# A change to a kernel

A Trainium2 kernel in raw Bass. Each change is traced through the code before it is run; then its result is given, and at the end why.

## The inputs

The reference program's inputs, by name, type and shape:

~~~text
x: float32 [128, 128, 384]
adj: float32 [128, 128, 128]
L0_gnn_Wl: float32 [2, 384, 384]
L0_gnn_bl: float32 [2, 384]
L0_gnn_Ws: float32 [2, 384, 384]
L0_gnn_bs: float32 [2, 384]
L0_gnn_Wr: float32 [2, 384, 384]
L0_gnn_br: float32 [2, 384]
L0_gnn_ln_w: float32 [2, 384]
L0_gnn_ln_b: float32 [2, 384]
L0_ffn_enc_w: float32 [384, 64]
L0_ffn_enc_b: float32 [64]
L0_ffn_sw_w: float32 [64, 8]
L0_ffn_sw_b: float32 [8]
L0_ffn_w1: float32 [8, 384, 64]
L0_ffn_b1: float32 [8, 64]
L0_ffn_w2: float32 [8, 64, 384]
L0_ffn_b2: float32 [8, 384]
~~~

## The kernel

This version passes the check below. Parts that the changes do not touch are left out, as marked.

~~~python
from contextlib import ExitStack
import numpy as np
import concourse.bass as bass
from concourse import mybir
F32 = mybir.dt.float32
F32R = mybir.dt.float32r
I32 = mybir.dt.int32
U32 = mybir.dt.uint32
ALU = mybir.AluOpType
ACT = mybir.ActivationFunctionType
AX_X = mybir.AxisListType.X
P = 128
# ... lines 13 to 18 left out
def build(nc, x, adj, Wl, bl, Ws, bs, Wr, br, ln_w, ln_b,
          enc_w, enc_b, sw_w, sw_b, w1, b1, w2, b2, out):
    B, S, D = x.shape
    L = Wl.shape[0]
    C = D // P
    E, _, R = w1.shape
# ... lines 25 to 31 left out
    SCALE, SHIFT, PROB, ID = D, D + 1, D + 2, D + 3
# ... lines 33 to 38 left out
    with ctx:
        def sb(name, shape, dt=F32, where=ctx):
            return where.enter_context(nc.sbuf_tensor(name, shape, dt))
        def sem(name):
            return ctx.enter_context(nc.semaphore(name))
        def per_layer(name):
            return [sem(f"{name}{l}") for l in range(L)]
        buckets = nc.dram_tensor("buckets", [TAIL + TILE, WORDS], F32, kind="Internal").ap()
        bank = [ctx.enter_context(nc.psum_tensor(f"bank{k}", [P, 512], F32)) for k in range(8)]
        ident = sb("ident", [P, P])
        ident_r = sb("ident_r", [P, P], F32R)
# ... lines 50 to 57 left out
        wt_in = [sem(f"wt_in{l}") for l in range(L)]
        zeroed, ident_made, ident_r_made = sem("zeroed"), sem("ident_made"), sem("ident_r_made")
        filled, route_consts_made = sem("filled"), sem("route_consts_made")
        wT_done, wT_hi_made, wT_lo_made = sem("wT_done"), sem("wT_hi_made"), sem("wT_lo_made")
# ... lines 62 to 64 left out
        w2_cleared, w2_high_made, w2_spare_made, w2_low_made = map(sem, (
            "w2_cleared", "w2_high_made", "w2_spare_made", "w2_low_made"))
        scattered = [sem(f"scattered{k}") for k in range(RING)]
        pads_made, pads_stored = sem("pads_made"), sem("pads_stored")
        ids_made, pads_cleared, row_consts = sem("ids_made"), sem("pads_cleared"), sem("row_consts")
# ... lines 70 to 78 stand in the diff
                return [sb(f"{name}{k}", shape, dt, gnn_ctx) for k in range(n)]
            stage = sb("stage", [P, 3, L, C, D], F32, gnn_ctx)
            x_in = ring_sb(2, "x_in", [P, D])
            x_res = sb("x_res", [P, D], F32, gnn_ctx)
            tail_out = sb("tail_out", [P, D], F32, gnn_ctx)
            adj_in = ring_sb(ADJS, "adj_in", [P, P])
# ... lines 85 to 92 stand in the diff
            deltaT_hi = sb("deltaT_hi", [P, 2 * P], F32R, gnn_ctx)
            deltaT_lo = sb("deltaT_lo", [P, 2 * P], F32R, gnn_ctx)
# ... lines 95 to 101 left out
            row_max, neg_max, exp_sum, sum_all, sum_own, denom, denom_sq, var_e, out_scale = (
                ring_sb(2, n, [P, 1]) for n in ("row_max", "neg_max", "exp_sum", "sum_all", "sum_own", "denom", "denom_sq",
                                                "var_e", "out_scale"))
            bn = ring_sb(2, "bn", [P, 6])
            mv = ring_sb(2, "mv", [P, 2])
# ... lines 107 to 125 left out
            earlier = sb("earlier", [P, P], F32, gnn_ctx)
# ... lines 127 to 152 left out
            x1_bn_done, x1_stats_done, x1_eps_added, x1_rstd_done, x1_scale_ready = map(sem, (
                "x1_bn_done", "x1_stats_done", "x1_eps_added", "x1_rstd_done", "x1_scale_ready"))
            x1T_done, x1Thi_ready, x1Tlo_ready, logits_done, rows_taken, logits_turned, logits_read = map(sem, (
                "x1T_done", "x1Thi_ready", "x1Tlo_ready", "logits_done", "rows_taken", "logits_turned", "logits_read"))
            sums_built = sem("sums_built")
            neg_ready, lowest_done, below_ready, odds_ready, odds_sum_done, prob_ready = map(sem, (
                "neg_ready", "lowest_done", "below_ready", "odds_ready", "odds_sum_done", "prob_ready"))
            key_done, best_done, one_hot_ready = map(sem, ("key_done", "best_done", "one_hot_ready"))
            carried, first_added, second_added, third_added, counts_ready = map(sem, (
                "carried", "first_added", "second_added", "third_added", "counts_ready"))
            places_done, placed_done, dest_done, ids_done, ids_moved, dest_ready = map(sem, (
                "places_done", "placed_done", "dest_done", "ids_done", "ids_moved", "dest_ready"))
            table, table_done, table_turned = map(sem, ("table", "table_done", "table_turned"))
            bias_loaded = sem("bias_loaded")
# ... lines 167 to 174 stand in the diff
                "uphi_ready", "downhi_ready", "uplo_ready", "downlo_ready"))
# ... lines 176 to 192 stand in the diff
            logits_of = turned_bank[:, P:P + BATCH * E]
            places_of = score_bank[:, 2 * P + BATCH * E:2 * P + 2 * BATCH * E]
            ends_of = score_bank[:, 2 * P + 2 * BATCH * E:2 * P + 2 * BATCH * E + E]
            rows_of = score_bank[0:1, 2 * P + 3 * BATCH * E:2 * P + 3 * BATCH * E + TILES]
            experts_of = score_bank[0:1, 2 * P + 3 * BATCH * E + TILES:2 * P + 3 * BATCH * E + 2 * TILES]
            twice_of = hT_bank[:, 0:TILES]
            route_parts = setup_bank[:, C * P:C * P + (C + 1) * E]
            weight_banks = (bank[4], bank[5], bank[6])
            LAG = 2
            UNITS = L * B
            FIRST, LAST = LAG + 1 + 3 * RING, B - 2 - ADJS
            assert RING % ADJS == 0 and FIRST % 2 == 1
            TURN_LAG, LOGIT_LAG, CHOICE_LAG, PLACE_LAG, SCATTER_LAG = LAG + 2, LAG + 3, LAG + 4, LAG + 5, LAG + 6
# ... lines 206 to 234 left out
            def later(n):
                return not isinstance(n, int) or n > 0
# ... lines 237 to 252 left out
            def passed(i):
                return min(UNITS, UNITS - (B + LAG - i)) if isinstance(i, int) and i >= B else 0
# ... lines 255 to 261 left out
            def w2_turn_before(i, half):
# ... lines 263 to 268 stand in the diff
                    def load_x(s, k):
                        if not isinstance(s, int) or s > 1:
                            sp.wait_ge(h0_ready, s - 1)
                        sp.dma_start(x_in[k][:], x[s, :, :]).then_inc(x_loaded[k], 16)
                    def load_adj(s, k):
                        if not isinstance(s, int) or s >= ADJS:
                            sp.wait_ge(delta_ready, place(s - ADJS, 1) + 1)
                        sp.dma_start(adj_in[k][:], adj[s, :, :]).then_inc(adj_loaded[k], 16)
                    def load_residual(s):
                        if later(s):
                            sp.wait_ge(x1_ready, s)
                        sp.dma_start(x_res[:], x[s, :, :]).then_inc(xres_loaded, 16)
# ... lines 281 to 290 left out
                    for l in range(L):
# ... lines 292 to 299 stand in the diff
                        sp.dma_start(b1_col[half * R:(half + 1) * R, :], b1.rearrange("e r -> r e"),
                                     allow_slow_non_contiguous=True).then_inc(const_in, 16)
                    load_x(2, 0)
                    def first_steps(i, key):
                        step(i, key)
                        if isinstance(i, int) and i == PAD_STEP:
                            sp.wait_ge(pads_made, 1)
                            for row in [e * CAP for e in range(E)] + [TAIL]:
                                sp.dma_start(buckets[row:row + TILE, :].rearrange("(p t) w -> p t w", t=T), pads[:]
                                             ).then_inc(pads_stored, 16)
                        if isinstance(i, int) and i == 0:
                            sp.wait_ge(wT_done, 3 * L * C)
                            raw_top, raw_bottom = w2_top[:].bitcast(F32), w2_bottom[:].bitcast(F32)
                            by_row = w2.rearrange("e r d -> r e d")
                            for c in range(C):
                                sp.dma_start(w1_all[:, :, c, :], w1[:, c * P:(c + 1) * P, :].rearrange("e p r -> p e r")
                                             ).then_inc(ffn_in, 16)
                            for half in range(2):
                                sp.dma_start(raw_top[half * R:(half + 1) * R, :, :], by_row).then_inc(ffn_in, 16)
                            sp.dma_start(raw_bottom[0:R, :, :], by_row).then_inc(ffn_in, 16)
                            sp.wait_ge(w2_cleared, 1)
                            for row in (HIGH, LOW):
                                sp.dma_start(raw_bottom[row:row + 1, :, :], b2.rearrange("(o e) d -> o e d", o=1)
                                             ).then_inc(ffn_in, 16)
                    steps(sp, first_steps)
                @block.tensor
                def _(pe):
                    def turn_h(v, n):
# ... lines 328 to 332 left out
                        if later(n):
                            pe.wait_ge(hThi_ready, n)
                        rows = h0 if l == 0 else h1[key % 2]
# ... lines 336 to 362 stand in the diff
                    def project_right(u, n, k):
                        pe.wait_ge(rightseed_ready, n + 1)
                        project(right_bank[:, 0:D], u[1], 2, k).then_inc(right_done, 1)
                    def turn_delta(n):
                        pe.wait_ge(delta_ready, n + 1)
                        if isinstance(n, int) and n == 1:
                            pe.wait_ge(route_made, 1)
                        if later(n):
                            pe.wait_ge(deltaTlo_ready, n)
                        pe.transpose(turned_bank[:, TURNED], delta[:], ident[:]).then_inc(deltaT_done, 1)
                    def aggregate(n, k):
                        o = ctx_banks[k][:, 0:D]
# ... lines 375 to 388 left out
                        pe.matmul(o, down_lo, right_hi[:], start=False, stop=True, skip_group_check=True
                                  ).then_inc(ctx_done, 1)
# ... lines 391 to 397 left out
                    def turn_x1_last(s, k, n):
                        pe.wait_ge(hThi_ready, n)
                        if later(s):
                            pe.wait_ge(rows_taken, s)
                        pe.transpose(hT_bank[:, TURNED_X1_LAST], rows[:, k, 2 * P:3 * P], ident[:]).then_inc(x1T_done, 1)
                    def score_bank_free(n, u):
                        if u or n == UNITS:
                            pe.wait_ge(delta_ready, n + 1 if u else n)
                        else:
                            pe.wait_ge(exp_done, n + 1)
                    def logits(s, k, n):
                        pe.wait_ge(x1Thi_ready, s + 1)
                        pe.wait_ge(x1Tlo_ready, s + 1)
                        pe.wait_ge(hThi_ready, n)
# ... lines 412 to 414 left out
                        for c in range(C):
                            last = pe.matmul(logit_rows_of[0:E, :], route_pair[:, c, 0:E], x1T_lo[:, c * P:(c + 1) * P],
                                             start=False, stop=(c == C - 1), skip_group_check=True)
                        last.then_inc(logits_done, 1)
# ... lines 419 to 436 left out
                    def make_router():
                        pe.wait_ge(const_in, 16 * CONST_LOADS)
                        for c in range(C):
                            last = pe.transpose(setup_bank[0:R, c * P:(c + 1) * P], enc_in[:, c, :], ident[:])
                        last.then_inc(encT_done, 1)
# ... lines 442 to 447 left out
                    def turn_weights(l):
                        pe.wait_ge(wt_in[l], 16 * 3)
                        for m in range(3):
                            for dc in range(C):
                                n = (l * 3 + m) * C + dc
                                if n >= 3:
                                    pe.wait_ge(wT_lo_made, n - 2)
                                for oc in range(C):
                                    last = pe.transpose(weight_banks[n % 3][:, oc * P:(oc + 1) * P],
                                                        stage[:, m, l, oc, dc * P:(dc + 1) * P], ident[:])
                                last.then_inc(wT_done, 1)
                    def open_banks():
# ... lines 460 to 468 stand in the diff
                            if u:
# ... lines 470 to 472 left out
                            turning = half == 1 and sample(i, key, TURN_LAG)
# ... lines 474 to 476 left out
                            if routed:
                                logits(*routed, n + 2 if t else UNITS)
                            if counted:
                                places(*counted, n, u)
                            if turning:
                                turn_x1_first(*turning, n)
                            if scored:
                                turn_logits(*scored, n)
                            if u:
                                turn_delta(n)
                            if t:
                                turn_h(t, n + 2)
# ... lines 489 to 496 stand in the diff
                                make_router()
# ... lines 498 to 500 left out
                    for l in range(L):
# ... lines 502 to 509 stand in the diff
                    pe.matmul(ends_of, ones[:], counts[(B // BATCH - 1) % 2][:, BATCH, :], start=True, stop=True
# ... lines 511 to 517 left out
                              ).then_inc(table_turned, 1)
                @block.scalar
# ... lines 520 to 526 stand in the diff
                            act.wait_ge(leftlo_ready, n)
                            act.wait_ge(lefthi_ready, n)
                        act.copy(left_bank[:, 0:D], bias_rep[0][:, u[1], :]).then_inc(leftseed_ready, 1)
                    def seed_right(u, n):
# ... lines 531 to 547 stand in the diff
                        if later(s):
                            act.wait_ge(hT_done, place(s - 1, 0) + 1)
                        act.activation(h0[:], x_in[k][:], ACT.Identity, bias=ln1_shift[:, 0:1],
                                       scale=ln1_scale[:, 0:1]).then_inc(h0_ready, 1)
                    def high_left(n):
                        act.wait_ge(left_done, n + 1)
                        if later(n):
                            act.wait_ge(ctx_done, n)
                        act.copy(left_hi[:], left_bank[:, 0:D]).then_inc(lefthi_ready, 1)
                    def high_right(n):
                        act.wait_ge(right_done, n + 1)
                        act.copy(right_hi[:], right_bank[:, 0:D]).then_inc(righthi_ready, 1)
                    def high_deltaT(n):
                        act.wait_ge(deltaT_done, n + 1)
                        if later(n):
                            act.wait_ge(downhi_ready, n)
                        act.copy(turned_hi[:], turned_bank[:, TURNED]).then_inc(deltaThi_ready, 1)
                    def take_logits(s, k):
# ... lines 566 to 570 left out
                        act.copy(logit_rows[k % BATCH * PART:k % BATCH * PART + 2 * E, :], logit_rows_of
                                 ).then_inc(rows_taken, 1)
                    def copy_hT(n, odd, l, routed):
# ... lines 574 to 587 stand in the diff
                    def high_x1T(s, n):
                        act.wait_ge(x1T_done, s + 1)
                        act.wait_ge(deltaTlo_ready, n)
                        if later(s):
                            act.wait_ge(logits_done, s)
                        act.copy(x1T_hi[:, 2 * P:3 * P], hT_bank[:, TURNED_X1_LAST])
                        act.copy(x1T_hi[:, 0:2 * P], turned_bank[:, TURNED_X1]).then_inc(x1Thi_ready, 1)
                    def route_odds(s):
# ... lines 596 to 598 left out
                        act.activation(odds[:].rearrange("p t e -> p (t e)"), below[:].rearrange("p t e -> p (t e)"),
                                       ACT.Exp, scale=-1.0).then_inc(odds_ready, BATCH)
                    def split_w2(e, copy):
                        if copy == 0:
# ... lines 603 to 605 left out
                            act.copy(w2_spare_top[e % 2][R:P, :], w2_top[R:P, e, :].bitcast(F32)).then_inc(w2_spare_made, 1)
                        elif copy == 1:
                            act.copy(w2_spare_bottom[e % 2][R:P, :], w2_bottom[R:P, e, :].bitcast(F32)
                                     ).then_inc(w2_spare_made, 1)
                        elif copy == 2:
                            act.copy(w2_top[0:R, e, :], w2_top[0:R, e, :].bitcast(F32))
                        else:
                            act.wait_ge(w2_spare_made, 2 * (e + 1))
                            act.copy(w2_bottom[0:LOW, e, :], w2_bottom[0:LOW, e, :].bitcast(F32)).then_inc(w2_high_made, 1)
                    def high_weights(l):
                        for m in range(3):
# ... lines 617 to 623 stand in the diff
                            finished = half == 1 and sample(i, key, LAG + 1)
                            turned_over = half == 0 and sample(i, key, LOGIT_LAG)
# ... lines 626 to 634 left out
                                high_x1T(turned_over[0], n)
# ... lines 636 to 642 stand in the diff
                                high_left(n)
# ... lines 644 to 657 left out
                    act.dma_start(swb_all[:], sw_b.partition_broadcast(P)).then_inc(const_in, 16)
# ... lines 659 to 661 left out
                    for l in range(L):
                        high_weights(l)
# ... lines 664 to 670 stand in the diff
                    def x_stats(s, k):
                        dve.wait_ge(x_loaded[k], 8 * (s - k) + 16)
                        if later(s):
                            dve.wait_ge(ln1_stats_done, s)
                        dve.bn_stats(ln1_bn[:], x_in[k][:]).then_inc(ln1_bn_done, 1)
                    def x_moments(s):
                        dve.wait_ge(ln1_bn_done, s + 1)
                        if later(s):
                            dve.wait_ge(ln1_scale_ready, s)
# ... lines 680 to 687 stand in the diff
                    def masked_sums(u, n, odd):
                        s, l, key = u
                        dve.wait_ge(exp_done, n + 1)
                        dve.wait_ge(adj_loaded[key % ADJS], 16 // ADJS * (s - key % ADJS) + 16)
                        if later(n):
# ... lines 693 to 696 left out
                        dve.tensor_tensor_reduce(delta[:], score_bank[:, EXPO], adj_in[key % ADJS][:], 1.0, 0.0,
                                                 ALU.mult, ALU.add, sum_all[odd][:]).then_inc(delta_ready, 1)
                        dve.wait_ge(delta_ready, n + 1)
                        dve.tensor_tensor_reduce(diagonal[:], delta[:], ident[:], 1.0, 0.0,
                                                 ALU.mult, ALU.add, sum_own[odd][:]).then_inc(own_ready, 1)
                    def denominator(n, odd):
                        dve.wait_ge(delta_ready, n + 1)
# ... lines 704 to 707 left out
                    def ctx_stats(n, odd):
                        dve.wait_ge(ctx_done, n + 1)
                        dve.bn_stats(bn[odd][:], ctx_banks[odd][:, 0:D]).then_inc(bn_done, 1)
# ... lines 711 to 715 left out
                    def centre(w, n, odd):
                        dve.wait_ge(stats_done, n + 1)
                        o = ctx_banks[odd][:, 0:D]
                        dve.scalar_tensor_tensor(o, o, mv[odd][:, 0:1], gamma[:, w[1], :],
                                                 ALU.subtract, ALU.mult).then_inc(centred, 1)
                    def scale_shift(w, n, odd):
# ... lines 722 to 724 left out
                        if l == 0:
                            if not isinstance(s, int) or s > 1:
                                dve.wait_ge(hT_done, place(s - 2, 1) + 1)
# ... lines 728 to 742 left out
                    def low_deltaT(n):
                        dve.wait_ge(deltaThi_ready, n + 1)
                        if later(n):
                            dve.wait_ge(downlo_ready, n)
                        dve.tensor_tensor(turned_lo[:], turned_bank[:, TURNED], turned_hi[:].bitcast(F32),
                                          ALU.subtract).then_inc(deltaTlo_ready, 1)
# ... lines 749 to 754 left out
                    def low_weights(l):
                        for m in range(3):
# ... lines 757 to 765 stand in the diff
                            dve.wait_ge(x1_stats_done, s)
                        dve.bn_stats(x1_bn[:], rows[:, k, 0:D]).then_inc(x1_bn_done, 1)
                        dve.wait_ge(x1_bn_done, s + 1)
                        if later(s):
# ... lines 770 to 772 left out
                    def low_x1T(s):
                        dve.wait_ge(x1Thi_ready, s + 1)
                        dve.tensor_tensor(x1T_lo[:, 2 * P:3 * P], hT_bank[:, TURNED_X1_LAST],
                                          x1T_hi[:, 2 * P:3 * P].bitcast(F32), ALU.subtract)
                        dve.tensor_tensor(x1T_lo[:, 0:2 * P], turned_bank[:, TURNED_X1],
                                          x1T_hi[:, 0:2 * P].bitcast(F32), ALU.subtract).then_inc(x1Tlo_ready, 1)
# ... lines 779 to 791 left out
                    def compare_logits(s):
                        dve.wait_ge(neg_ready, s + 1)
                        dve.tensor_reduce(lowest[:], neg_logits[:], AX_X, ALU.min).then_inc(lowest_done, BATCH)
# ... lines 795 to 798 left out
                        dve.tensor_tensor(below[:], neg_logits[:], lowest[:].unsqueeze(2).broadcast_to([P, BATCH, E]),
                                          ALU.subtract).then_inc(below_ready, BATCH)
                    def weigh(s, k):
                        first = k - (BATCH - 1)
                        dve.wait_ge(odds_ready, s + 1)
                        dve.tensor_reduce(odds_sum[:], odds[:], AX_X, ALU.add).then_inc(odds_sum_done, BATCH)
# ... lines 805 to 812 left out
                    def choose(s):
                        dve.wait_ge(key_done, s + 1)
                        dve.tensor_reduce(best[:], key_of[:], AX_X, ALU.max).then_inc(best_done, BATCH)
# ... lines 816 to 854 left out
                    def tile_table():
# ... lines 856 to 858 left out
                        dve.tensor_tensor(o["held"], ends_of[0:TILES, :], o["bases"], ALU.subtract).then_inc(table, 1)
# ... lines 860 to 866 left out
                        dve.tensor_scalar(o["tiles_of"], o["rounded"], ROUNDER, None, ALU.subtract).then_inc(table, 1)
# ... lines 868 to 872 left out
                        dve.tensor_reduce(o["tiles_upto"], o["lower_tiles"], AX_X, ALU.add).then_inc(table, 1)
# ... lines 874 to 877 left out
                        dve.tensor_reduce(o["expert"], o["behind"], AX_X, ALU.add).then_inc(table, 1)
# ... lines 879 to 889 left out
                        dve.tensor_reduce(o["end"], o["own_end"], AX_X, ALU.add).then_inc(table, 1)
# ... lines 891 to 897 left out
                        dve.tensor_tensor(o["twice"], o["in_buckets"], o["row"], ALU.subtract).then_inc(table, 1)
# ... lines 899 to 905 left out
                        for t in range(T):
# ... lines 907 to 912 stand in the diff
                        dve.memset(logit_rows[:], 0.0).then_inc(pads_cleared, 1)
# ... lines 914 to 917 left out
                        dve.tensor_copy(ident_r[:], ident[:]).then_inc(ident_r_made, 1)
                    def centre_encoder():
                        turned_enc = setup_bank[0:R, 0:C * P]
                        dve.wait_ge(encT_done, 1)
                        dve.tensor_reduce(enc_sum[:], turned_enc, AX_X, ALU.add).then_inc(enc_summed, 1)
# ... lines 923 to 925 left out
                        dve.tensor_scalar(encT[:], turned_enc.rearrange("r (c p) -> r c p", c=C), enc_mean[:, 0:1], None,
                                          ALU.subtract).then_inc(encT_made, 1)
# ... lines 928 to 939 left out
                    def step(i, key):
                        for half, u, w, v, _ in slots(i, key):
# ... lines 942 to 980 left out
                                read_logits(*scored)
# ... lines 982 to 988 stand in the diff
                                row_maximum(n + 1, 1 - odd)
# ... lines 990 to 1004 left out
                    for l in range(L):
# ... lines 1006 to 1016 left out
                    steps(dve, first_steps)
# ... lines 1018 to 1029 stand in the diff
                            pool.wait_ge(x1_rstd_done, s)
                        pool.nop(nofuse=True)
# ... lines 1032 to 1068 left out
                    def cut_high(n):
                        pool.wait_ge(deltaThi_ready, n + 1)
                        if later(n):
                            pool.wait_ge(ctx_done, n)
# ... lines 1073 to 1115 left out
                    def step(i, key):
                        for half, u, w, _, t in slots(i, key):
# ... lines 1118 to 1133 left out
                            if half == 0 and known(i + 2, 0, key + 2) and not (isinstance(i, int) and i < LAG):
                                x_scale(i + 2)
# ... lines 1136 to 1142 stand in the diff
                    pool.nop(nofuse=True)
# ... lines 1144 to 1152 stand in the diff
                    pool.wait_ge(sums_built, 1)
# ... lines 1154 to 1180 left out
        with ffn_ctx:
            def ring_sb(n, name, shape, dt=F32):
                return [sb(f"{name}{k}", shape, dt, ffn_ctx) for k in range(n)]
# ... lines 1184 to 1198 left out
            n2_act_ready, n2_dve_ready, turned, first_copied, last_copied = map(sem, (
                "n2_act_ready", "n2_dve_ready", "turned", "first_copied", "last_copied"))
            w1_picked, b1_picked, hidden_done, gelu_ready, gelu_top_ready, gelu_bottom_ready = map(sem, (
# ... lines 1202 to 1219 left out
            with nc.Block() as block:
# ... lines 1221 to 1243 left out
                def _(pe):
                    def turn(j, k):
# ... lines 1246 to 1251 left out
                        for c in range(C):
                            o = first[:, c * TILE:(c + 1) * TILE] if c < 2 else last_bank[:, 0:TILE]
                            for t in range(T):
                                last = pe.transpose(o[:, t * P:(t + 1) * P],
                                                    n2_rows[k % 2][:, t, c * P:(c + 1) * P], ident[:])
                        last.then_inc(turned, 1)
                    def hidden(j, k):
# ... lines 1259 to 1264 left out
                        for c in range(C):
                            last = pe.matmul(o, w1_pick[k % 2][:, c, :, :].rearrange("p h r -> p (h r)"),
# ... lines 1267 to 1291 left out
                def _(act):
                    def normalise(j, k):
# ... lines 1294 to 1296 left out
                        act.activation(n2_rows[k % 2][:, 0, :], tok[k][:, 0, 0:D], ACT.Identity,
                                       bias=tok[k][:, 0, SHIFT:SHIFT + 1], scale=tok[k][:, 0, SCALE:SCALE + 1]
# ... lines 1299 to 1315 left out
                    def gelu(j, k):
# ... lines 1317 to 1321 left out
                        act.activation(gelu_out[k % 2][:], hidden_banks[k % 2][:, 0:TILE], ACT.Gelu,
                                       bias=b1_pick[k % 2][:, 0:1]).then_inc(gelu_ready, 1)
# ... lines 1324 to 1432 left out
~~~

## The check

Each version is built for the chip and then run in the instruction-level simulator with its race detector on. The run must end, and the outputs must be finite and agree with the reference within bounds. A version can fail by a data race, a semaphore race, a deadlock, NaN or inf, wrong values, a read of memory that it has not written, or a refusal by the build. The simulator fills memory that was never written with NaN and refuses most reads of bytes that still belong to an earlier tile.

## Change 1, to the kernel above

~~~diff
--- before.py
+++ after.py
@@ -70,9 +70,12 @@
         ends_done, tiles_ready = sem("ends_done"), sem("tiles_ready")
         gnn_ctx = ExitStack()
         with gnn_ctx:
-            wT_hi = sb("wT_hi", [P, L, 3, C, D], F32R, gnn_ctx)
-            wT_lo = sb("wT_lo", [P, L, 3, C, D], F32R, gnn_ctx)
-            bias_rep = [sb(f"bias_rep{m}", [P, L, D], F32, gnn_ctx) for m in range(3)]
+            wT_hi = sb("wT_hi", [P, L, 2, C, D], F32R, gnn_ctx)
+            wT_lo = sb("wT_lo", [P, L, 2, C, D], F32R, gnn_ctx)
+            own_hi = sb("own_hi", [P, L, C, P + D + P], F32R, gnn_ctx)
+            own_lo = sb("own_lo", [P, L, C, P + D + P], F32R, gnn_ctx)
+            bias_rep = [sb(f"bias_rep{m}", [P, L, D], F32, gnn_ctx) for m in range(2)]
+            own_seed = sb("own_seed", [P, L, P + D + P], F32, gnn_ctx)
             gamma = sb("gamma", [P, L, D], F32, gnn_ctx)
             beta = sb("beta", [P, L, D], F32, gnn_ctx)
             def ring_sb(n, name, shape, dt=F32):
@@ -85,8 +88,6 @@
             h0 = sb("h0_", [P, D], F32, gnn_ctx)
             h1 = ring_sb(2, "h1_", [P, D])
             hT = sb("hT", [P, D], F32, gnn_ctx)
-            hT_hi = ring_sb(2, "hT_hi", [P, D], F32R)
-            hT_lo = ring_sb(2, "hT_lo", [P, D], F32R)
             delta = sb("delta", [P, P], F32, gnn_ctx)
             diagonal = sb("diagonal", [P, P], F32, gnn_ctx)
             turned_hi, turned_lo = (sb(n, [P, P], F32R, gnn_ctx) for n in ("turned_hi", "turned_lo"))
@@ -167,8 +168,8 @@
             ln1_bn_done, ln1_stats_done = sem("ln1_bn_done"), sem("ln1_stats_done")
             ln1_eps_added, ln1_rstd_done, ln1_scale_ready = sem("ln1_eps_added"), sem("ln1_rstd_done"), sem("ln1_scale_ready")
             h0_ready = sem("h0_ready")
-            hT_done, hT_ready, hThi_ready, hTlo_ready = map(sem, ("hT_done", "hT_ready", "hThi_ready", "hTlo_ready"))
-            scores_done, max_done, negmax_ready, exp_done = map(sem, ("scores_done", "max_done", "negmax_ready", "exp_done"))
+            hT_done, hThi_ready, hTlo_ready = map(sem, ("hT_done", "hThi_ready", "hTlo_ready"))
+            own_done, max_done, negmax_ready, exp_done = map(sem, ("own_done", "max_done", "negmax_ready", "exp_done"))
             delta_ready, own_ready, deltaT_done, deltaThi_ready, deltaTlo_ready = map(sem, (
                 "delta_ready", "own_ready", "deltaT_done", "deltaThi_ready", "deltaTlo_ready"))
             uphi_ready, downhi_ready, uplo_ready, downlo_ready = map(sem, (
@@ -176,17 +177,22 @@
             denom_done, denomsq_done = map(sem, ("denom_done", "denomsq_done"))
             opened = sem("opened")
             selfseed_ready, leftseed_ready, rightseed_ready = map(sem, ("selfseed_ready", "leftseed_ready", "rightseed_ready"))
-            self_done, left_done, right_done, ctx_done = map(sem, ("self_done", "left_done", "right_done", "ctx_done"))
+            left_done, right_done, ctx_done = map(sem, ("left_done", "right_done", "ctx_done"))
+            seed_cleared = sem("seed_cleared")
             selfterm_ready, lefthi_ready, leftlo_ready, righthi_ready, rightlo_ready = map(sem, (
                 "selfterm_ready", "lefthi_ready", "leftlo_ready", "righthi_ready", "rightlo_ready"))
             bn_done, stats_done, eps_added, scale_ready, centred, tail_done, relu_done = map(sem, (
                 "bn_done", "stats_done", "eps_added", "scale_ready", "centred", "tail_done", "relu_done"))
             x1_ready = sem("x1_ready")
             hT_bank, turned_bank, score_bank = bank[0], bank[1], bank[7]
-            left_bank, right_bank, self_bank = bank[2], bank[3], bank[4]
+            left_bank, right_bank, own_bank = bank[2], bank[3], bank[4]
             ctx_banks = (bank[5], bank[6])
             setup_bank = bank[1]
-            SCORES, EXPO, TURNED = slice(0, P), slice(P, 2 * P), slice(0, P)
+            EXPO, TURNED = slice(P, 2 * P), slice(0, P)
+            SLOT = (slice(0, P), slice(P + D, P + D + P))
+            WINDOW = (slice(0, P + D), slice(P, P + D + P))
+            SCORES = (slice(0, P), slice(D, P + D))
+            SELF = (slice(P, P + D), slice(0, D))
             TURNED_X1, TURNED_X1_LAST = slice(2 * P, 4 * P), slice(3 * P, 4 * P)
             PART = P // BATCH
             logit_rows_of = hT_bank[0:2 * E, TURNED_X1_LAST]
@@ -263,6 +269,10 @@
                 n = 2 * (i - W_STEP) + half - W_COPIES if isinstance(i, int) else -1
                 return divmod(n, W_COPIES) if 0 <= n < W_COPIES * E and n % W_COPIES < 2 else None
             CONST_LOADS, BIAS_LOADS, FFN_LOADS = 8, 3, C + 5
+            def w_hi(l, m, c):
+                return own_hi[:, l, c, P:P + D] if m == 1 else wT_hi[:, l, m // 2, c, :]
+            def w_lo(l, m, c):
+                return own_lo[:, l, c, P:P + D] if m == 1 else wT_lo[:, l, m // 2, c, :]
             with nc.Block() as block:
                 @block.sync
                 def _(sp):
@@ -292,8 +302,9 @@
                         for m, w in enumerate((Wl, Ws, Wr)):
                             sp.dma_start(stage[:, m, l, :, :],
                                          w[l, :, :].rearrange("(c p) d -> p c d", p=P)).then_inc(wt_in[l], 16)
-                    for m, b in enumerate((bl, bs, br)):
+                    for m, b in enumerate((bl, br)):
                         sp.dma_start(bias_rep[m][:], b.partition_broadcast(P)).then_inc(bias_loaded, 16)
+                    sp.dma_start(own_seed[:, :, P:P + D], bs.partition_broadcast(P)).then_inc(bias_loaded, 16)
                     sp.dma_start(gamma[:], ln_w.partition_broadcast(P)).then_inc(const_in, 16)
                     sp.dma_start(beta[:], ln_b.partition_broadcast(P)).then_inc(const_in, 16)
                     for half in range(2):
@@ -336,27 +347,25 @@
                         for c in range(C):
                             last = pe.transpose(hT_bank[:, c * P:(c + 1) * P], rows[:, c * P:(c + 1) * P], ident[:])
                         last.then_inc(hT_done, 1)
-                    def scores(n):
-                        pe.wait_ge(hT_ready, n + 1)
-                        if later(n):
-                            pe.wait_ge(delta_ready, n)
-                        for c in range(C):
-                            hc = hT[:, c * P:(c + 1) * P]
-                            last = pe.matmul(score_bank[:, SCORES], hc, hc, start=(c == 0), stop=(c == C - 1))
-                        last.then_inc(scores_done, 1)
                     def project(o, l, m, k):
                         for c in range(C):
-                            hi, lo = hT_hi[k][:, c * P:(c + 1) * P], hT_lo[k][:, c * P:(c + 1) * P]
-                            w_hi, w_lo = wT_hi[:, l, m, c, :], wT_lo[:, l, m, c, :]
-                            pe.matmul(o, hi, w_hi, start=False, stop=False, skip_group_check=True)
-                            pe.matmul(o, hi, w_lo, start=False, stop=False, skip_group_check=True)
-                            last = pe.matmul(o, lo, w_hi, start=False, stop=(c == C - 1), skip_group_check=True)
+                            hi, lo = own_hi[:, l, c, SLOT[k]], own_lo[:, l, c, SLOT[k]]
+                            pe.matmul(o, hi, w_hi(l, m, c), start=False, stop=False, skip_group_check=True)
+                            pe.matmul(o, hi, w_lo(l, m, c), start=False, stop=False, skip_group_check=True)
+                            last = pe.matmul(o, lo, w_hi(l, m, c), start=False, stop=(c == C - 1), skip_group_check=True)
                         return last
-                    def project_self(u, n, k):
+                    def own_products(u, n, k):
+                        l = u[1]
                         pe.wait_ge(hThi_ready, n + 1)
                         pe.wait_ge(hTlo_ready, n + 1)
                         pe.wait_ge(selfseed_ready, n + 1)
-                        project(self_bank[:, 0:D], u[1], 1, k).then_inc(self_done, 1)
+                        for c in range(C):
+                            hi, lo = own_hi[:, l, c, SLOT[k]], own_lo[:, l, c, SLOT[k]]
+                            own_w_hi, own_w_lo = own_hi[:, l, c, WINDOW[k]], own_lo[:, l, c, WINDOW[k]]
+                            pe.matmul(own_bank[:], hi, own_w_hi, start=False, stop=False, skip_group_check=True)
+                            pe.matmul(own_bank[:], hi, own_w_lo, start=False, stop=False, skip_group_check=True)
+                            last = pe.matmul(own_bank[:], lo, own_w_hi, start=False, stop=(c == C - 1), skip_group_check=True)
+                        last.then_inc(own_done, 1)
                     def project_left(u, n, k):
                         pe.wait_ge(leftseed_ready, n + 1)
                         project(left_bank[:, 0:D], u[1], 0, k).then_inc(left_done, 1)
@@ -460,9 +469,10 @@
                         pe.wait_ge(wT_lo_made, 3 * C * L)
                         pe.wait_ge(wT_hi_made, 3 * C * L)
                         pe.wait_ge(ident_r_made, 1)
-                        for b in (left_bank, right_bank, self_bank, *ctx_banks):
-                            last = pe.matmul(b[:, 0:D], ident_r[:], wT_hi[:, 0, 0, 0, :], start=True, stop=True)
-                        last.then_inc(opened, 1)
+                        for b in (left_bank, right_bank, own_bank, *ctx_banks):
+                            pe.matmul(b[:, 0:D], ident_r[:], wT_hi[:, 0, 0, 0, :], start=True, stop=True)
+                        pe.matmul(own_bank[:, D:D + P], ident_r[:], wT_hi[:, 0, 0, 0, 0:P], start=False, stop=True,
+                                  skip_group_check=True).then_inc(opened, 1)
                     def step(i, key):
                         for half, u, _, v, t in slots(i, key):
                             n = passed(i)
@@ -489,8 +499,7 @@
                             if turning:
                                 turn_x1_last(*turning, n + 2 if t else UNITS)
                             if v:
-                                scores(n + 1)
-                                project_self(v, n + 1, 1 - odd)
+                                own_products(v, n + 1, 1 - odd)
                             if u:
                                 aggregate(n, odd)
                             if u and isinstance(i, int) and i == 0:
@@ -502,8 +511,7 @@
                         turn_weights(l)
                     open_banks()
                     turn_h((1, 0, 1), 1)
-                    scores(0)
-                    project_self((0, 0, 0), 0, 0)
+                    own_products((0, 0, 0), 0, 0)
                     steps(pe, step)
                     pe.wait_ge(counts_ready, B)
                     pe.wait_ge(placed_done, B)
@@ -520,7 +528,9 @@
                 def _(act):
                     def exponentials(n, odd):
                         act.wait_ge(negmax_ready, n + 1)
-                        act.activation(score_bank[:, EXPO], score_bank[:, SCORES], ACT.Exp, bias=neg_max[odd][:, 0:1],
+                        if later(n):
+                            act.wait_ge(delta_ready, n)
+                        act.activation(score_bank[:, EXPO], own_bank[:, SCORES[odd]], ACT.Exp, bias=neg_max[odd][:, 0:1],
                                        scale=float(D) ** -0.5, accum_out=exp_sum[odd][:, 0:1]).then_inc(exp_done, 1)
                     def seed_left(u, n):
                         if later(n):
@@ -531,17 +541,20 @@
                         if later(n):
                             act.wait_ge(rightlo_ready, n)
                             act.wait_ge(righthi_ready, n)
-                        act.copy(right_bank[:, 0:D], bias_rep[2][:, u[1], :]).then_inc(rightseed_ready, 1)
-                    def seed_self(u, n):
+                        act.copy(right_bank[:, 0:D], bias_rep[1][:, u[1], :]).then_inc(rightseed_ready, 1)
+                    def seed_own(u, n, k):
                         if later(n):
+                            act.wait_ge(exp_done, n)
                             act.wait_ge(selfterm_ready, n)
-                        act.copy(self_bank[:, 0:D], bias_rep[1][:, u[1], :]).then_inc(selfseed_ready, 1)
+                        else:
+                            act.wait_ge(seed_cleared, 2)
+                        act.copy(own_bank[:], own_seed[:, u[1], WINDOW[k]]).then_inc(selfseed_ready, 1)
                     def self_term(n, odd):
-                        act.wait_ge(self_done, n + 1)
+                        act.wait_ge(own_done, n + 1)
                         act.wait_ge(own_ready, n + 1)
                         if not isinstance(n, int) or n > 1:
                             act.wait_ge(tail_done, n - 1)
-                        act.activation(ctx_banks[odd][:, 0:D], self_bank[:, 0:D], ACT.Copy,
+                        act.activation(ctx_banks[odd][:, 0:D], own_bank[:, SELF[odd]], ACT.Copy,
                                        scale=sum_own[odd][:, 0:1]).then_inc(selfterm_ready, 1)
                     def normalise_x(s, k):
                         act.wait_ge(ln1_scale_ready, s + 1)
@@ -574,14 +587,14 @@
                         kind = (ACT.Copy, ACT.Relu)[l]
                         act.wait_ge(hT_done, n + 1)
                         if later(n):
-                            act.wait_ge(scores_done, n)
                             act.wait_ge(hTlo_ready, n)
-                        act.activation(hT[:], hT_bank[:, 0:D], kind).then_inc(hT_ready, 1)
+                        act.activation(hT[:], hT_bank[:, 0:D], kind)
                         if routed:
                             take_logits(*routed)
                         if not isinstance(n, int) or n > 1:
                             act.wait_ge(right_done, n - 1)
-                        act.activation(hT_hi[odd][:], hT_bank[:, 0:D], kind).then_inc(hThi_ready, 1)
+                        act.activation(own_hi[:, l, :, SLOT[odd]], hT_bank[:, 0:D].rearrange("p (c t) -> p c t", c=C), kind
+                                       ).then_inc(hThi_ready, 1)
                     def relu(s):
                         act.wait_ge(tail_done, place(s, 1) + 1)
                         act.activation(tail_out[:], tail_out[:], ACT.Relu).then_inc(relu_done, 1)
@@ -617,7 +630,7 @@
                             for dc in range(C):
                                 n = (l * 3 + m) * C + dc
                                 act.wait_ge(wT_done, n + 1)
-                                act.copy(wT_hi[:, l, m, dc, :], weight_banks[n % 3][:, 0:D]).then_inc(wT_hi_made, 1)
+                                act.copy(w_hi(l, m, dc), weight_banks[n % 3][:, 0:D]).then_inc(wT_hi_made, 1)
                     def step(i, key):
                         for half, u, _, v, t in slots(i, key):
                             n = passed(i)
@@ -636,7 +649,7 @@
                             if u:
                                 self_term(n, odd)
                             if v:
-                                seed_self(v, n + 1)
+                                seed_own(v, n + 1, 1 - odd)
                             if w2_turn(i, half):
                                 split_w2(*w2_turn(i, half))
                             if u:
@@ -664,7 +677,7 @@
                     act.wait_ge(opened, 1)
                     copy_hT(1, 1, 0, None)
                     act.wait_ge(bias_loaded, 16 * BIAS_LOADS)
-                    seed_self((0, 0, 0), 0)
+                    seed_own((0, 0, 0), 0, 0)
                     steps(act, step)
                 @block.vector
                 def _(dve):
@@ -680,8 +693,8 @@
                         dve.nop(nofuse=True)
                         dve.bn_aggr(ln1_mv[:], ln1_bn[:]).then_inc(ln1_stats_done, 1)
                     def row_maximum(n, odd):
-                        dve.wait_ge(scores_done, n + 1)
-                        dve.tensor_reduce(row_max[odd][:], score_bank[:, SCORES], AX_X, ALU.max).then_inc(max_done, 1)
+                        dve.wait_ge(own_done, n + 1)
+                        dve.tensor_reduce(row_max[odd][:], own_bank[:, SCORES[odd]], AX_X, ALU.max).then_inc(max_done, 1)
                         dve.wait_ge(max_done, n + 1)
                         dve.tensor_scalar(neg_max[odd][:], row_max[odd][:], -float(D) ** -0.5, None,
                                           ALU.mult).then_inc(negmax_ready, 1)
@@ -757,9 +770,8 @@
                             for dc in range(C):
                                 n = (l * 3 + m) * C + dc
                                 dve.wait_ge(wT_hi_made, n + 1)
-                                dve.tensor_tensor(wT_lo[:, l, m, dc, :], weight_banks[n % 3][:, 0:D],
-                                                  wT_hi[:, l, m, dc, :].bitcast(F32),
-                                                  ALU.subtract).then_inc(wT_lo_made, 1)
+                                dve.tensor_tensor(w_lo(l, m, dc), weight_banks[n % 3][:, 0:D],
+                                                  w_hi(l, m, dc).bitcast(F32), ALU.subtract).then_inc(wT_lo_made, 1)
                     def x1_stats(s, k):
                         dve.wait_ge(x1_ready, s + 1)
                         if later(s):
@@ -907,6 +919,8 @@
                             dve.tensor_scalar(again[:, :, t], twice_of, per_tile["position"][:, t:t + 1], float(2 * TOKENS),
                                               ALU.is_gt, ALU.mult).then_inc(tiles_ready, 1)
                     def constants():
+                        for k in range(2):
+                            dve.memset(own_seed[:, :, SLOT[k]], 0.0).then_inc(seed_cleared, 1)
                         dve.memset(w2_bottom[R:P, :, :].bitcast(F32), 0.0).then_inc(w2_cleared, 1)
                         dve.memset(pads[:], 0.0).then_inc(pads_cleared, 1)
                         dve.memset(per_tile["ends"][:, E:E + 1], float(TAIL + TILE))
@@ -982,7 +996,7 @@
                             if u:
                                 low_deltaT(n)
                             if v:
-                                dve.wait_ge(scores_done, n + 2)
+                                dve.wait_ge(own_done, n + 2)
                             if counted:
                                 read_places(counted[0])
                             if v:
@@ -1018,12 +1032,12 @@
                     tile_table()
                 @block.gpsimd
                 def _(pool):
-                    def split_hT(n, odd):
+                    def split_hT(n, odd, l):
                         pool.wait_ge(hThi_ready, n + 1)
                         if not isinstance(n, int) or n > 1:
                             pool.wait_ge(right_done, n - 1)
-                        pool.tensor_tensor(hT_lo[odd][:], hT[:], hT_hi[odd][:].bitcast(F32), ALU.subtract
-                                           ).then_inc(hTlo_ready, 1)
+                        pool.tensor_tensor(own_lo[:, l, :, SLOT[odd]], hT[:].rearrange("p (c t) -> p c t", c=C),
+                                           own_hi[:, l, :, SLOT[odd]].bitcast(F32), ALU.subtract).then_inc(hTlo_ready, 1)
                     def x1_scale(s, k):
                         pool.wait_ge(x1_stats_done, s + 1)
                         if later(s):
@@ -1136,7 +1150,7 @@
                             if measured:
                                 x1_scale(*measured)
                             if t:
-                                split_hT(n + 2, odd)
+                                split_hT(n + 2, odd, t[1])
                     pool.memset(minus_half[:], -0.5)
                     pool.memset(ident[:], 0.0).then_inc(zeroed, 1)
                     pool.wait_ge(zeroed, 1)
@@ -1144,9 +1158,9 @@
                     pool.affine_select(out=ident[:], in_=ident[:], compare_op=ALU.not_equal, fill=1.0,
                                        base=0, pattern=[[-1, P]], channel_multiplier=1).then_inc(ident_made, 1)
                     x_scale(0)
-                    split_hT(0, 0)
+                    split_hT(0, 0, 0)
                     x_scale(1)
-                    split_hT(1, 1)
+                    split_hT(1, 1, 0)
                     for e in range(E):
                         pool.memset(rank[:, e:e + 1], float(E - e))
                     pool.memset(pair_sums[:], 0.0).then_inc(sums_built, 1)
~~~

### Trace

1. The hunks, in order.
- Allocation: `wT_hi`/`wT_lo` drop to 2 matrices; `own_hi`/`own_lo` [P, L, C, P+D+P] and `own_seed` are new; `bias_rep` drops to 2.
- `hT_hi`, `hT_lo` rings removed.
- Semaphores: `hT_ready`, `scores_done`, `self_done` go; `own_done`, `seed_cleared` come.
- bank[4] becomes `own_bank`; `SLOT`, `WINDOW`, `SCORES`, `SELF` are new.
- `w_hi`/`w_lo` place m == 1 in the middle of `own_hi`/`own_lo`.
- SP loads `bs` into `own_seed[:, :, P:P + D]`.
- PE: `scores` removed; `own_products` writes all of `own_bank`; `open_banks` gains one matmul.
- ACT: `exponentials` reads `own_bank` and waits on `delta_ready`; `seed_own`; `self_term`; `copy_hT` loses one wait and one increment.
- DVE: `row_maximum` reads `own_bank`; two memsets of `own_seed`.
- Pool: `split_hT` writes `own_lo[..., SLOT[odd]]`.

2. Shapes. `WINDOW[k]` is P+D wide and is copied into the 512-column `own_bank[:]`. That fits only for D = 384 and C = 3, which agrees with `c < 2 else last_bank` and `rows[:, k, 2 * P:3 * P]`. The kinds `(ACT.Copy, ACT.Relu)[l]` give L = 2.
- k = 0: window columns 0:512 hold slot 0 (0:128) and Ws (128:512). `SCORES[0]` = 0:128 and `SELF[0]` = 128:512.
- k = 1: window columns 128:640 hold Ws (bank 0:384) and slot 1 (bank 384:512). `SCORES[1]` = 384:512 and `SELF[1]` = 0:384.

The matmul has N = 512, exactly one bank. Neither window reads the other slot.

3. Space per partition. Old: 2×27648 (wT) + 9216 (bias) + 6144 (hT rings) = 70656 bytes. New: 2×18432 + 2×15360 + 6144 + 5120 = 78848 bytes. Growth is 8192 bytes. The other allocations are left out, so the total cannot be formed.

4. Written-bits. The Trainium skill (PSUM — Partial Sum Buffer) states that a first matmul clears the bits of its whole bank, that matmul writes set them per column, and that ScalarE writes leave them alone. `start=True` on `own_bank[:, 0:D]` sets columns 0:384. The added `start=False` matmul on `D:D + P` overwrites 384:512 and sets those bits. All 512 bits are then set, so `own_products` adds onto the seed. `opened` still receives one increment, on the last matmul.

5. First writes. `own_seed` gets its middle from the DMA, and `bias_loaded` still counts 2+1 = 3 = `BIAS_LOADS`. Both slots are set by memsets, met by `wait_ge(seed_cleared, 2)` at n = 0. The Ws columns come from `high_weights` and `low_weights`, which `open_banks` waits for. Slots are written by `copy_hT` with its own `l`; its call inside `step` is left out. `split_hT(n + 2, odd, t[1])` names the layer of unit n+2, as `turn_h(t, n + 2)` does. The prologue uses layer 0 for units 0 and 1, and `turn_h((1, 0, 1), 1)` confirms unit 1 is layer 0.

6. Slot reuse. `copy_hT(n)` overwrites slot `odd` after `wait_ge(right_done, n - 1)`, so `project_right(n-2)` has finished. `own_products(n-2)` is issued one half-step earlier on PE, and matmuls complete in program order. Both readers of the slot are therefore done.

7. Who orders the write of `hT` before Pool reads it? ACT now runs `act.activation(hT[:], hT_bank[:, 0:D], kind)` with no increment, then the `own_hi` activation with `.then_inc(hThi_ready, 1)`. `split_hT` waits for `hThi_ready >= n + 1` and reads `hT`. The old `split_hT` did not wait on `hT_ready` either. It rested on the same pair: an earlier ACT write covered by a later ACT increment on a queue that the Trainium skill (PSUM — Partial Sum Buffer) calls strict FIFO. `high_x1T` has the same shape: two copies with one increment, and `logits` on PE reads all of `x1T_hi`. The removed increment served only `scores`. FIFO issue alone does not prove completion order, so a small doubt remains, unchanged by this diff.

8. Removed waits.
- `scores` waited on `hT_ready` and `delta_ready >= n`. The latter kept PE out of `score_bank` while `masked_sums(n-1)` read EXPO. It moves to `exponentials`, which overwrites EXPO and now waits `delta_ready >= n`.
- `copy_hT` lost `scores_done >= n`. PE no longer reads `hT`, and Pool's read stays covered by `hTlo_ready >= n`.

9. Accesses to `own_bank` for unit n, in order:
- ACT seed; PE waits `selfseed_ready >= n+1`.
- PE products; DVE `row_maximum` waits `own_done >= n+1`.
- ACT `exponentials` waits `negmax_ready >= n+1`, which follows `max_done`.
- ACT `self_term(n)` waits `own_ready >= n+1`. That follows `delta_ready`, then `exp_done`, then the DVE read.
- `seed_own(n+1)` waits `exp_done >= n+1` and `selfterm_ready >= n+1`.

With numbers: seed 1 needs both at 1, and seed 7 needs both at 7. After the last unit `v` is empty and no seed is issued. No two engines meet in bank 4.

10. Does `score_bank` lose an order that `scores` gave through PE's queue? `places` writes that bank. `score_bank_free` waits `delta_ready >= n + 1` when `u` holds, so EXPO write n and read n are finished. `exponentials(n+1)` follows `own_products(n+1)`, which is issued after `places` in the same half. DVE's `read_places` sits between `wait_ge(own_done, n + 2)` and `row_maximum(n + 1)`, the position it held with `scores_done`. The next `exponentials` therefore comes after it through `negmax_ready`. The bodies of `places` and `read_places` are left out.

11. Deadlock? The scores of n+1 now also need `selfseed_ready >= n+2` and `hTlo_ready >= n+2`.
- PE half n: `turn_delta(n)`, `turn_h(n+2)`, `own_products(n+1)`, `aggregate(n)`. `project_self` stood at that point with the same three waits.
- ACT issues `self_term(n)` then `seed_own(n+1)`. It needs `own_ready >= n+1` from `masked_sums(n)` and `tail_done >= n-1`.
- DVE now blocks on `own_done >= n+2` after `low_deltaT(n)`. `masked_sums(n)` must precede that point, since `low_deltaT` depends on `delta`.
- `tail_done >= n-1` concerns unit n-2. ACT instructions ahead of `self_term(n)` could need DVE work placed after the block, but those step lines are left out.
- The new `delta_ready >= n` wait is already implied, because seed n follows `self_term(n-1)`.

The printed lines close no cycle.

12. Values. The scores become hi·hi + hi·lo + lo·hi on a zero seed, the split the projections use, with only lo·lo dropped. Chunk c of the stationary slot meets chunk c of the window, so the contraction matches for both the scores and the Ws part. `m // 2` maps 0 to 0 and 2 to 1, and `bias_rep[1]` now holds `br` for `seed_right`.

13. Operands. ACT writes float32r with a strided free pattern and reads PSUM. Pool touches SBUF only. The memsets write float32 `own_seed`, which only ACT reads. The ACT writes into PSUM are 4-byte.

14. No fault follows from the printed lines. The open risks, in the order they would be met, are the 8192 extra bytes at build, a cycle through the unseen step order, and score precision. The riskiest new access is `seed_own` overwriting the whole bank that `row_maximum`, `exponentials` and `self_term` read; `act.wait_ge(exp_done, n)` and `act.wait_ge(selfterm_ready, n)` close it. The version is expected to pass.

Verdict before the run: it passes the check (chance of passing: 66 in 100).

### Result

The version failed with a data race.

~~~text
PsumBankConflict: PSUM bank conflict (core 0): Activation READ(bank0) and the earlier PE WRITE(bank0) both use PSUM bank 0, partitions 0-31, and nothing orders them: the earlier instruction is PE instruction #366 and engine Activation is only synchronized with PE instructions through #365.
Prior Instruction I-1364 :  PE Matmult wait:S[hThi_ready]>=9 out=[dt.float32@bank0_set+384:[[512, 128], [1, 128]]] in=[dt.float32@ident_set:[[128, 128], [1, 128]], dt.float32@rows_set+256:[[3104, 128], [1, 128]]] start_tensor_calc=True stop_tensor_calc=True is_transpose=True tile_size=(128, 128) tile_position=(0, 0)  update:S[x1T_done]++1
Current Instruction I-17344 : ACT Activation wait:S[hTlo_ready]>=9 out=[dt.float32@hT_set:[[384, 128], [1, 384]]] in=[dt.float32@bank0_set:[[512, 128], [1, 384]], 0, 1, 0] func=ActivationFunctionType.Relu 
~~~

## Why change 1 failed

Another version passed the same check. Against the failing version:

~~~diff
--- before.py
+++ after.py
@@ -494,10 +494,10 @@
                                 turn_logits(*scored, n)
                             if u:
                                 turn_delta(n)
+                            if turning:
+                                turn_x1_last(*turning, n + 2 if t else UNITS)
                             if t:
                                 turn_h(t, n + 2)
-                            if turning:
-                                turn_x1_last(*turning, n + 2 if t else UNITS)
                             if v:
                                 own_products(v, n + 1, 1 - odd)
                             if u:
~~~

The message's pair is `turn_x1_last` (I-1364, `bank0_set+384`, increments `x1T_done`) and the first activation of `copy_hT` (I-17344, reading bank 0 columns 0:384). The deciding rule is in the Trainium skill (PSUM — Partial Sum Buffer), and the message agrees: two engines must not touch one bank × quadrant unordered, even at disjoint columns.

PE issues `turn_h(t, n + 2)`, then `turn_x1_last`, then the products. The waits of 9 give n + 2 = 9. `copy_hT(9)` waits `hT_done >= 10`, likely raised by the last transpose of `turn_h(9)`, #365. `turn_x1_last` is #366; its `hThi_ready >= 9` was already met by `turn_h(9)`, and neither printed wait ahead of the read covers it.

The same PE order stands in the passing kernel. There `act.wait_ge(scores_done, n)` protected it: the value 9 came from `scores(8)`, issued after `turn_x1_last`. Change 1 deleted that wait.

The repair moves `turn_x1_last` ahead of `turn_h`. PE completes matmuls in program order, as the same page states, so `hT_done` now covers the write. That cures this pair.

On a chip (not run), an overlap of the two raises `PSUM_COLLISION`, and colliding reads mostly return wrong data; whether they overlap depends on timing.

The trace in hindsight. Step 8 went wrong: "`copy_hT` lost `scores_done >= n`. PE no longer reads `hT`, and Pool's read stays covered by `hTlo_ready >= n`." It assumed that the wait guarded only the destination `hT`. It never asked what else PE issued before the increment of `scores_done`, nor who else writes the source bank.

The printed code shows both. `turn_x1_last` writes `hT_bank[:, TURNED_X1_LAST]`, and the PE step places it after `turn_h(t, n + 2)` and before `scores(n + 1)`. Steps 9 and 10 listed accesses for `own_bank` and `score_bank`; no step did so for `hT_bank`.

Step 11's list of the PE half, "`turn_delta(n)`, `turn_h(n+2)`, `own_products(n+1)`, `aggregate(n)`", drops `turn_x1_last`. Step 14's "No fault follows from the printed lines" is false. Step 6's "Both readers of the slot are therefore done" miscounts, without bearing on this failure: `project_left` also reads the slot through `project`, and its place in the PE step is not printed. Step 1 calls `SCORES` new, but it was a single slice before and the diff only redefines it. The byte sums of step 3 (70656, 78848, 8192) recount correctly, and the three open risks of step 14 did not fail the passing version.

To carry over. When a wait on a PE semaphore is removed, list every PE instruction issued between the increment still waited on and the increment no longer waited on. Check each one's PSUM bank, not its columns, against the banks the waiting engine reads or writes next.
